# A change to a kernel

A Trainium2 kernel in raw Bass. Each change is traced through the code before it is run; then its result is given, and at the end why.

## The inputs

From the reference program:

~~~python
kernel_name = 'mk_gnn_ffn_d1_gnn_r16_0338d9'
~~~

The reference program's inputs, by name, type and shape:

~~~text
x: float32 [625, 768]
src: int32 [20000]
dst: int32 [20000]
L0_gnn_W1: float32 [768, 1024]
L0_gnn_a_src1: float32 [4, 256]
L0_gnn_a_dst1: float32 [4, 256]
L0_gnn_b1: float32 [1024]
L0_gnn_g1: float32 [1024]
L0_gnn_be1: float32 [1024]
L0_gnn_Wr1: float32 [768, 1024]
L0_gnn_br1: float32 [1024]
L0_gnn_W2: float32 [1024, 768]
L0_gnn_a_src2: float32 [1, 768]
L0_gnn_a_dst2: float32 [1, 768]
L0_gnn_b2: float32 [768]
L0_gnn_g2: float32 [768]
L0_gnn_be2: float32 [768]
L0_gnn_Wr2: float32 [1024, 768]
L0_gnn_br2: float32 [768]
L0_ffn_ln1_g: float32 [768]
L0_ffn_ln1_b: float32 [768]
L0_ffn_ln2_g: float32 [768]
L0_ffn_ln2_b: float32 [768]
L0_ffn_Wq: float32 [12, 768, 64]
L0_ffn_Wk: float32 [12, 768, 64]
L0_ffn_Wv: float32 [12, 768, 64]
L0_ffn_Wp: float32 [768, 768]
L0_ffn_bp: float32 [768]
L0_ffn_Wg: float32 [768, 8]
L0_ffn_W1: float32 [8, 768, 3072]
L0_ffn_b1: float32 [8, 3072]
L0_ffn_W2: float32 [8, 3072, 768]
L0_ffn_b2: float32 [8, 768]
~~~

## The kernel

This version passes the check below. Parts that the changes do not touch are left out, as marked.

~~~python
from contextlib import ExitStack
import concourse.bass as bass
from concourse import mybir
F32, F16, I32, U32 = mybir.dt.float32, mybir.dt.float16, mybir.dt.int32, mybir.dt.uint32
ACT = mybir.ActivationFunctionType
ALU = mybir.AluOpType
AX_X = mybir.AxisListType.X
BIG = 1e30
BANK = 512
SLOT = 2 * BANK
SLOTS = 4
def item_plan(T, HEADS, FH, FC):
    plan = [(("edges",), "D"), (("bounds",), "D")]
# ... lines 14 to 49 left out
    for t in range(T + 3):
        if t < T:
            plan.append((("proj", t), "D"))
        if 2 <= t < T + 2:
# ... lines 54 to 61 stand in the diff
                   W1, b1, W2, b2, out):
    N, D = x.shape
    NE = src.shape[0]
    P = 125
    T = N // P
    HEADS, HID = g_as1.shape
    HC = HEADS * HID
    FH, _, HS = Wq.shape
    E, _, DF = W1.shape
    KD, KH = D // 128, HC // 128
    FC = FH * HS // 128
# ... lines 73 to 77 left out
    C, CW = 6, DF // 6
    CK = CW // 128
    assert CW == BANK and C % 2 == 0
    BR = 128
    NB = T + E - 1
    assert BR * T >= N
    plan = item_plan(T, HEADS, FH, FC)
    item = {name: n for n, (name, _) in enumerate(plan)}
# ... lines 86 to 95 stand in the diff
        SW = 6144
        area = ctx.enter_context(nc.sbuf_tensor("area", [128, 6 * SW], F32))
        TW, XW, CWD = KH * (N + 1), T * D, T * N
        low = ctx.enter_context(nc.sbuf_tensor("low", [128, TW + 2 * XW + CWD], F32))
        psum = ctx.enter_context(nc.psum_tensor("psum", [128, SLOTS * SLOT], F32))
        def A(slot, at, n, parts=128):
            return area[0:parts, slot * SW + at:slot * SW + at + n]
        def v3(ap, a):
            return ap.rearrange("p (a b) -> p a b", a=a)
        T_ = low[:, 0:TW]
        X_ = low[0:P, TW:TW + XW]
        S_ = low[0:P, TW + XW:TW + 2 * XW]
# ... lines 108 to 111 left out
        total = v3(S_, T)
# ... lines 113 to 126 left out
        zero16 = A(2, 3869, BANK // 2).bitcast(F16)
# ... lines 128 to 157 left out
        ROWS = 5
        abuf = [low[0:P, TW + 2 * XW + i * N:TW + 2 * XW + (i + 1) * N] for i in range(ROWS)]
        attT = [[v3(A(4, at + part * T * 64, T * 64, P).bitcast(F16), T) for part in range(2)]
# ... lines 161 to 167 stand in the diff
        w1_s = [[v3(A(c, q * W1W, W1W).bitcast(F16), KD) for q in range(2)] for c in range(C)]
        w2_s = [[v3(A(c, 2 * W1W + q * W2W, W2W).bitcast(F16), CK) for q in range(2)] for c in range(C)]
        RING = 6
        raw = [low[:, at + q * W1W:at + (q + 1) * W1W] for at in (TW, TW + 2 * XW, TW + XW) for q in range(2)]
        assert W1W == W2W and 2 * W1W + D <= XW and 2 * W1W <= CWD
        y_o = low[:, TW + 2 * W1W:TW + 2 * W1W + D]
        xt = T_[:, 0:D]
# ... lines 175 to 185 left out
        U = len(UNITS)
# ... lines 187 to 194 left out
        smalls = ctx.enter_context(nc.sbuf_tensor("smalls", [128, 528], F32))
        carved = [0]
        def small(parts, *shape, dt=F32):
            n = 1
            for k in shape:
                n *= k
            v = smalls[0:parts, carved[0]:carved[0] + n]
            carved[0] += n
            assert carved[0] <= 528
            if dt is not F32:
                v = v.bitcast(dt)
            return v3(v, shape[0]) if len(shape) == 2 else v
        ident, ones = small(128, 128), small(128, 128)
        stats, mv = small(P, T, 12), small(P, T, 2)
        rstd, half = small(P, T), small(P, T)
        a_src, a_dst = small(P, T, HEADS), small(P, T, HEADS)
        big = small(P, 1)
# ... lines 212 to 228 stand in the diff
            v = A(2, at2[0], n, parts)
            at2[0] += n
            assert at2[0] <= SW
            return v3(v, shape[0]) if len(shape) == 2 else v
        lg, sel, cum = scratch(P, T, E), scratch(P, T, E), scratch(P, T + 1, E)
        tmx, pos_f = scratch(P, T), scratch(P, T)
        iota8, desc8, zero8 = scratch(P, E), scratch(P, E), scratch(P, E)
        nblk, nblk_sum, start, active, active_sum, order, base8, junk8 = (scratch(P, E) for _ in range(8))
        block_no, match, prod, tab_f = scratch(1, NB), scratch(1, NB, E), scratch(1, NB, E), scratch(1, 4, NB)
# ... lines 238 to 245 stand in the diff
        edges_in, rows1_in, rows2_in = sem("edges_in"), sem("rows1_in"), sem("rows2_in")
        arows1_in, arows2_in, x2_in, small_in = sem("arows1_in"), sem("arows2_in"), sem("x2_in"), sem("small_in")
        w1g_in, wr1g_in, w2g_in, wr2g_in = sem("w1g_in"), sem("wr1g_in"), sem("w2g_in"), sem("wr2g_in")
        wq_in, wk_in, wv_in, wp_in, late_in = sem("wq_in"), sem("wk_in"), sem("wv_in"), sem("wp_in"), sem("late_in")
# ... lines 250 to 252 left out
        step = sem("step")
# ... lines 254 to 262 left out
        ln_done = {n: sem(f"ln_{n}") for n in ("x0", "n1", "n2")}
        row_ok, pair_ok, neg_ok, exp_ok, prob_ok = (sem(n) for n in ("row_ok", "pair_ok", "neg_ok", "exp_ok", "prob_ok"))
        epi_a, epi_b, epi_c = sem("epi_a"), sem("epi_b"), sem("epi_c")
        summed = sem("summed")
        b2_high, b1_high, b1_ok = sem("b2_high"), sem("b1_high"), sem("b1_ok")
        zeroed = sem("zeroed")
        weights_split = sem("weights_split")
        g_high, g_low = sem("g_high"), sem("g_low")
        w_high, w_low = sem("w_high"), sem("w_low")
# ... lines 272 to 278 stand in the diff
        turned_ok = sem("turned_ok")
        xt_in, xt_used, xtT, ht_ok = sem("xt_in"), sem("xt_used"), sem("xtT"), sem("ht_ok")
# ... lines 281 to 288 stand in the diff
            return psum[0:parts, s * SLOT:s * SLOT + n]
        def free(pe, name):
            if item[name] >= SLOTS:
                who, n = emptied[item[name] - SLOTS]
                pe.wait_ge(act_emptied if who == "A" else dve_emptied, n)
        def done(eng, name):
            eng.wait_ge(made, item[name] + 1)
        def was_emptied(eng, name):
            who, n = emptied[item[name]]
            eng.wait_ge(act_emptied if who == "A" else dve_emptied, n)
        def tview(name, k, n, parts=128):
            return v3(place(name, k * 128, parts), k)[:, :, 0:n]
        def bcast(row, parts):
            return bass.AP(tensor=row.tensor, offset=row.offset, ap=[[0, parts], [1, row.shape[0]]])
        def spread(ap, shape, keep):
            steps = [[0, shape[1]], [0, shape[2]]]
# ... lines 305 to 311 stand in the diff
            wait_split(eng, a, unit_of[w, c, 1])
        HALVES = (slice(0, 64), slice(64, 128))
        AHEAD, PER_STEP = 3, U // (C + 2)
        assert U % (C + 2) == 0
        def slice_(convert, a, b, k):
            for u in range(k * PER_STEP, (k + 1) * PER_STEP):
# ... lines 318 to 325 stand in the diff
                a = eng.value_load(tab[0:1, 1, bass.ds(b, 1)], min_val=0, max_val=E - 1)
                is_first = eng.value_load(tab[0:1, 2, bass.ds(b, 1)], min_val=0, max_val=1)
                new_next = eng.value_load(tab[0:1, 3, bass.ds(b, 1)], min_val=0, max_val=1)
                SPLIT = C + 2 - AHEAD
                with eng.If(is_first > 0):
                    for s_ in range(SPLIT):
                        block_steps(b, e, s_)
                        slice_(convert, a, b, s_ + AHEAD)
                with eng.Else():
                    for s_ in range(SPLIT):
                        block_steps(b, e, s_)
                with eng.If(new_next > 0):
                    for s_ in range(SPLIT, C + 2):
                        block_steps(b, e, s_)
                        slice_(convert, a + 1, b + 1, s_ - SPLIT)
                with eng.Else():
                    for s_ in range(SPLIT, C + 2):
                        block_steps(b, e, s_)
                block_end(b)
        block = ctx.enter_context(nc.Block())
        @block.sync
        def _(sp):
            sp.dma_start(edge_i[:, 0, :], src.rearrange("(g n) -> g n", g=G)).then_inc(edges_in, 16)
            sp.dma_start(edge_i[:, 1, :], dst.rearrange("(g n) -> g n", g=G)).then_inc(edges_in, 16)
            for t in range(T):
                for r0, r1 in ((0, 112), (112, P)):
                    sp.dma_start(tok[r0:r1, t, :], x[t * P + r0:t * P + r1, :]).then_inc(x_in[t], 16)
            sp.dma_start(w1_g, g_W1.rearrange("(k p) n -> p k n", p=128)).then_inc(w1g_in, 16)
            sp.dma_start(wr1_g, g_Wr1.rearrange("(k p) n -> p k n", p=128)).then_inc(wr1g_in, 16)
            for r, a in zip(row_a, (g_as1, g_ad1)):
                sp.dma_start(r, bcast(a.rearrange("h c -> (h c)"), P)).then_inc(arows1_in, 16)
            for n, a in (("br1", g_br1), ("b1", g_b1), ("g1", g_g1), ("be1", g_be1)):
                sp.dma_start(row1[n], bcast(a, P)).then_inc(rows1_in, 16)
# ... lines 359 to 361 left out
            sp.dma_start(wg_s[:, :, :], Wg.rearrange("(k p) e -> p k e", p=128)).then_inc(small_in, 16)
            done(sp, ("count", T - 1))
            sp.dma_start(v3(staged, KH), g_W2.rearrange("(k p) n -> p k n", p=128)).then_inc(w2g_in, 16)
            sp.wait_ge(g_low, 1)
            sp.dma_start(v3(staged, KH), g_Wr2.rearrange("(k p) n -> p k n", p=128)).then_inc(wr2g_in, 16)
            sp.wait_ge(epi_c, T)
            for n, a in (("br2", g_br2), ("b2", g_b2), ("g2", g_g2), ("be2", g_be2)):
                sp.dma_start(row2[n], bcast(a, P)).then_inc(rows2_in, 16)
            for r, a in zip(row_a2, (g_as2, g_ad2)):
                sp.dma_start(r, bcast(a.rearrange("h c -> (h c)"), P)).then_inc(arows2_in, 16)
# ... lines 372 to 375 left out
            sp.wait_ge(g_low, 2)
            load_heads(staged[:, 0:KD * D], Wv, wv_in)
            done(sp, ("agg", 2, T - 1))
            for t in range(T):
                sp.dma_start(total[:, t, :], x[t * P:(t + 1) * P, :]).then_inc(x2_in, 16)
            sp.wait_ge(w_low, 1)
            load_heads(staged[:, 0:KD * D], Wq, wq_in)
            sp.wait_ge(epi_b, 2 * T)
            load_heads(wk_staged, Wk, wk_in)
            done(sp, ("KT", FC - 1))
            for q, half_ in enumerate(wp_staged):
# ... lines 387 to 399 stand in the diff
                is_first = sp.value_load(tab[0:1, 2, bass.ds(b, 1)], min_val=0, max_val=1)
# ... lines 401 to 407 stand in the diff
                            wait_split(sp, a, u - RING + U, -1)
                        if w == 1:
                            half_chunk = W1[bass.ds(e, 1), q * D // 2:(q + 1) * D // 2, c * CW:(c + 1) * CW]
# ... lines 411 to 415 left out
        def _(pool):
            n = [0]
            def link(ins):
                n[0] += 1
                ins.then_inc(pstep, 1)
                pool.wait_ge(pstep, n[0])
            link(pool.memset(ones, 0.0))
            link(pool.affine_select(out=ident, in_=ones, compare_op=ALU.not_equal, fill=1.0, base=0,
                                    pattern=[[-1, 128]], channel_multiplier=1))
# ... lines 425 to 428 left out
            link(pool.iota(iota16[:, 0:N], pattern=[[1, N]], base=0, channel_multiplier=0,
                           allow_small_or_imprecise_dtypes=True))
            link(pool.iota(first_node, pattern=[[P, T]], base=0, channel_multiplier=0,
                           allow_small_or_imprecise_dtypes=True))
            link(pool.iota(g_i[:, 0:1], pattern=[[1, 1]], base=1, channel_multiplier=1,
                           allow_small_or_imprecise_dtypes=True))
            pool.iota(g_i[:, 1:2], pattern=[[1, 1]], base=G, channel_multiplier=-1,
                      allow_small_or_imprecise_dtypes=True).then_inc(consts, 1)
            norms = [0]
            def inverse_root(t0, t1):
                norms[0] += 1
                pool.wait_ge(var_ok, norms[0])
                link(pool.tensor_scalar(rstd[:, t0:t1], mv[:, t0:t1, 1], EPS, None, ALU.add))
# ... lines 442 to 458 stand in the diff
                link(pool.tensor_copy(high_low[0], whole))
                pool.tensor_tensor(high_low[1], whole, high_low[0], ALU.subtract).then_inc(weights_split, 1)
            inverse_root(0, T)
            pool.wait_ge(rows1_in, 64)
            for t in range(T):
                pool.wait_ge(epi_a, t + 1)
                link(pool.tensor_tensor(agg1[:, t, :], agg1[:, t, :], row1["g1"], ALU.mult))
                pool.tensor_tensor(agg1[:, t, :], agg1[:, t, :], row1["be1"], ALU.add).then_inc(epi_b, 1)
# ... lines 467 to 469 left out
            for t in range(T + 1):
                if t < T:
                    pool.wait_ge(epi_a, T + t + 1)
                    link(pool.tensor_tensor(agg2[:, t, :], agg2[:, t, :], row2["g2"], ALU.mult))
                    pool.tensor_tensor(agg2[:, t, :], agg2[:, t, :], row2["be2"], ALU.add).then_inc(epi_b, 1)
# ... lines 475 to 480 left out
            pool.memset(q_places[-1], 0.0).then_inc(zeroed, 1)
            pool.wait_ge(w_low, 3)
            link(pool.memset(causal, 0.0))
            link(pool.affine_select(out=causal[:, N - P:N], in_=causal[:, N - P:N], compare_op=ALU.is_ge, fill=-BIG,
                                    base=0, pattern=[[-1, P]], channel_multiplier=1))
            pool.wait_ge(hT_low, T)
            link(pool.memset(ones16, 1.0))
            link(pool.memset(before, 1.0))
# ... lines 489 to 494 stand in the diff
                      allow_small_or_imprecise_dtypes=True).then_inc(consts, 1)
            done(pool, ("QT", FC - 1))
            pool.memset(A(4, 0, 2 * T * 128, P), 0.0).then_inc(zeroed, 1)
# ... lines 498 to 536 stand in the diff
            last = [-1]
            def emptied_by(name, ins):
                assert plan[item[name]][1] == "A" and item[name] > last[0]
                last[0] = item[name]
                ins.then_inc(act_emptied, 1)
# ... lines 542 to 551 left out
            for d in range(T):
# ... lines 553 to 556 left out
                act.sem_inc(distance_ok[d], 1)
                act.sem_inc(src_act_ready[d], 1)
                with act.Fori(0, groups) as i:
                    act.wait_ge(src_act_ready[d], i + 1)
                    act.activation(distance[:, 0:N], iota16[:, 0:N], ACT.Abs, scale=-1.0,
                                   bias=eT[:, 0, J - 1, bass.ds(lo + i, 1)]).then_inc(distance_ok[d], 1)
                    act.wait_ge(distance_ok[d], i + 2)
                    act.sem_inc(act_turn, 1)
# ... lines 565 to 574 left out
            def graph_high(loaded, high_low):
                act.wait_ge(loaded, 16)
                act.activation(high_low[0], staged, ACT.Copy, scale=SCALE_UP).then_inc(g_high, 1)
            for layer, heads in ((1, HEADS), (2, 1)):
                if layer == 2:
                    graph_high(w2g_in, w2_parts)
                    for t in range(T):
# ... lines 582 to 585 left out
                        act.activation(h1T[0][:, :, t * P:(t + 1) * P], tview(("h1T", t), KH, P), ACT.Copy).then_inc(h1_high, 1)
# ... lines 587 to 625 left out
            for t in range(T):
# ... lines 627 to 637 left out
                act.activation(hT[0][:, :, t * P:(t + 1) * P], raw_, ACT.Copy).then_inc(hT_high, 1)
# ... lines 639 to 641 left out
            act.wait_ge(zeroed, 1)
# ... lines 643 to 650 left out
            for c in range(FC):
                done(act, ("KT", c))
                act.activation(KT[0][:, c, 0:N], place(("KT", c), N), ACT.Copy, scale=1.0 / SCALE_UP).then_inc(part_high, 1)
            n = T * FH
            act.wait_ge(zeroed, 2)
            for i in range(n + 3):
                if 2 <= i < n + 2:
# ... lines 658 to 661 left out
                    act.activation(attT[i % 2][0][:, 0:k, 0:P], tview(("attT", i - 2), k, P, P),
                                   ACT.Copy).then_inc(part_high, 1)
# ... lines 664 to 671 left out
            for t in range(T):
                done(act, ("OT", t))
                act.activation(OT[0][:, :, t * P:(t + 1) * P], tview(("OT", t), KD, P), ACT.Copy).then_inc(OT_high, 1)
# ... lines 675 to 681 stand in the diff
                    ins = act.activation(h2T[:, k, t * P:(t + 1) * P], tview(("h2T", t), KD, P)[:, k, :],
                                         ACT.Identity, scale=cols[:, 2, k:k + 1], bias=cols[:, 3, k:k + 1])
                emptied_by(("h2T", t), ins)
                if t >= 1:
                    copy(("gate", t - 1), lg[:, t - 1, :], place(("gate", t - 1), E, P))
            copy(("gate", T - 1), lg[:, T - 1, :], place(("gate", T - 1), E, P))
            act.wait_ge(routed, 1)
            act.sem_inc(hid_cp, 2)
# ... lines 690 to 698 stand in the diff
            def tokens_high(b):
                act.wait_ge(turned_ok, b + 1)
                act.wait_ge(hid_mm, b * C + C)
                act.activation(ht[0], turned, ACT.Copy).then_inc(hthi_ok, 1)
            def block_steps(b, e, s_):
                if s_ < C:
                    act.wait_ge(hid_mm, b * C + (C + s_ + 1))
# ... lines 706 to 717 stand in the diff
                    act.wait_ge(hid_used, b * C + (C + c - 1))
                    act.activation(hidT[c % 2][0], v3(psum[:, (2 + c % 2) * BANK:(3 + c % 2) * BANK], CK),
                                   ACT.Copy).then_inc(hidhi_ok, 1)
# ... lines 721 to 738 stand in the diff
            def link(ins):
                n[0] += 1
                ins.then_inc(step, 1)
                dve.wait_ge(step, n[0])
            last = [-1]
            def emptied_by(name, ins):
                assert plan[item[name]][1] == "D" and item[name] > last[0]
                last[0] = item[name]
                ins.then_inc(dve_emptied, 1)
# ... lines 748 to 773 left out
            dve.sem_inc(bounds_v, 1)
            done(dve, ("edges",))
            dve.tensor_reduce(vm, place(("edges",))[0:2 * T, BANK:BANK + G], AX_X, ALU.max).then_inc(bounds_v, 1)
# ... lines 777 to 810 left out
            for d in range(T):
# ... lines 812 to 815 left out
                with dve.Fori(0, groups) as i:
                    dve.wait_ge(oh_used[d], i + 1)
                    dve.sem_inc(dve_turn, 1)
# ... lines 819 to 831 left out
                dve.tensor_tensor(diag, diag, ident[0:P, 0:P], ALU.add).then_inc(counted, 1)
# ... lines 833 to 840 left out
            def graph_attention(layer, heads, width, agg, bias_row):
                n_, before_ = heads * T, 0 if layer == 1 else HEADS * T
                source_diagonals(layer, 0)
                for i in range(n_ + 3):
# ... lines 845 to 863 left out
                    if i >= 3:
                        dve.wait_ge(inverted, g - 2)
                        h, t = divmod(i - 3, T)
                        q = slice((g - 3) % 4, (g - 3) % 4 + 1)
                        done(dve, ("agg", layer, i - 3))
                        emptied_by(("agg", layer, i - 3), dve.scalar_tensor_tensor(
# ... lines 870 to 876 stand in the diff
            variance(agg1, HC)
            for t in range(T):
                normal(agg1[:, t, :], agg1[:, t, :], t).then_inc(epi_a, 1)
            def graph_low(n, high_low):
                dve.wait_ge(g_high, n)
                dve.scalar_tensor_tensor(out=high_low[1], in0=staged, scalar=SCALE_UP, in1=high_low[0], op0=ALU.mult,
                                         op1=ALU.subtract).then_inc(g_low, 1)
            graph_low(1, w2_parts)
            for t in range(T):
# ... lines 886 to 889 left out
                dve.scalar_tensor_tensor(out=res1[:, t, :], in0=agg1[:, t, :], scalar=0.0, in1=res1[:, t, :],
                                         op0=ALU.max, op1=ALU.add).then_inc(epi_c, 1)
# ... lines 892 to 906 left out
            def weights_low(n, whole, high_low):
                dve.wait_ge(w_high, n)
                dve.scalar_tensor_tensor(out=high_low[1], in0=whole, scalar=SCALE_UP, in1=high_low[0], op0=ALU.mult,
                                         op1=ALU.subtract).then_inc(w_low, 1)
            def hT_lows(t):
                dve.wait_ge(hT_high, t + 1)
                columns = slice(t * P, (t + 1) * P)
                dve.tensor_tensor(hT[1][:, :, columns], v3(hT_raw[t % 2], KD), hT[0][:, :, columns],
                                  ALU.subtract).then_inc(hT_low, 1)
# ... lines 916 to 944 left out
            for c in range(FC):
# ... lines 946 to 948 left out
                for q, rows in enumerate(HALVES):
                    hi_, lo_ = QT[2 * c + q]
                    ins = dve.scalar_tensor_tensor(
# ... lines 952 to 960 left out
            dve.wait_ge(zeroed, 2)
# ... lines 962 to 990 left out
            for t in range(T):
                columns = slice(t * P, (t + 1) * P)
                dve.wait_ge(OT_high, t + 1)
# ... lines 994 to 1000 stand in the diff
            dve.wait_ge(late_in, LATE)
            for t in range(T):
                done(dve, ("proj", t))
                emptied_by(("proj", t), dve.scalar_tensor_tensor(
                    out=tok[:, t, :], in0=place(("proj", t), D, P), scalar=1.0 / SCALE_UP, in1=tok[:, t, :],
                    op0=ALU.mult, op1=ALU.add))
                was_emptied(dve, ("proj", t))
                link(dve.tensor_tensor(tok[:, t, :], tok[:, t, :], bp_row, ALU.add))
                variance(tok, D, t, t + 1)
# ... lines 1010 to 1017 stand in the diff
            link(dve.tensor_reduce(tmx, sel, AX_X, ALU.max))
            dve.tensor_tensor(sel16, sel, by_token(tmx), ALU.is_equal).then_inc(sel_ok, 1)
            dve.tensor_tensor(sel, sel, by_token(tmx), ALU.is_equal).then_inc(sel_ok, 1)
            done(dve, ("rank",))
            emptied_by(("rank",), dve.tensor_copy(cum, v3(place(("rank",), (T + 1) * E, P), T + 1)))
# ... lines 1023 to 1032 left out
            link(dve.tensor_tensor(order, active_sum, active, ALU.subtract))
            link(dve.tensor_scalar(base8, start, float(BR), None, ALU.mult))
            for t in range(T):
# ... lines 1036 to 1047 stand in the diff
            link(dve.tensor_tensor(prod, over(block_no, 1), over(start, 2), ALU.is_equal))
            link(dve.tensor_tensor(prod, prod, match, ALU.mult))
            link(dve.tensor_reduce(tab_f[:, 2, :], prod, AX_X, ALU.add))
            link(dve.tensor_copy(tab_f[:, 3, NB - 1:NB], zero8[0:1, 0:1]))
# ... lines 1052 to 1063 stand in the diff
                high_, low_ = unit_parts(u)
                dve.wait_ge(high_ok, a * U + (u + 1))
                dve.tensor_tensor(low_, raw_view(u), high_, ALU.subtract).then_inc(low_ok, 1)
# ... lines 1067 to 1072 left out
            def tokens_low(b):
                dve.wait_ge(hthi_ok, b + 1)
                dve.tensor_tensor(ht[1], turned, ht[0], ALU.subtract).then_inc(ht_ok, 1)
            def first_tokens(b):
                turn_in(b)
                tokens_low(b)
            def block_steps(b, e, s_):
                if s_ == 3:
                    turn_in(b + 1)
                if 1 <= s_ <= C:
                    c = s_ - 1
                    dve.wait_ge(hidhi_ok, b * C + (c + 1))
                    dve.tensor_tensor(hidT[c % 2][1], v3(psum[:, (2 + c % 2) * BANK:(3 + c % 2) * BANK], CK),
                                      hidT[c % 2][0], ALU.subtract).then_inc(hid_relu, 1)
                    if c == C - 1:
# ... lines 1088 to 1094 stand in the diff
            expert_blocks(dve, low_part, first_tokens, block_steps, block_end)
        @block.tensor
        def _(pe):
# ... lines 1098 to 1105 left out
            def product(name, k, left, right, width, parts):
                free(pe, name)
                at = 0
                while at < width:
                    w = min(BANK, width - at)
                    for q in range(k):
                        ins = pe.matmul(place(name)[0:parts, at:at + w], left(q), right(q)[:, at:at + w],
                                        start=(q == 0), stop=(q == k - 1))
                    at += w
                ins.then_inc(made, 1)
# ... lines 1116 to 1121 left out
            pe.transpose(out_e[0:2 * T, BANK:BANK + G], v_b, ident[0:G, 0:G]).then_inc(made, 1)
            pe.wait_ge(bounds_v, 2)
            pe.transpose(place(("bounds",))[0:1, 0:2 * T], vm, ident[0:2 * T, 0:2 * T]).then_inc(made, 1)
            for t in range(T):
                pe.wait_ge(ln_done["x0"], t + 1)
# ... lines 1127 to 1129 left out
            for d in range(T):
                pe.sem_inc(oh_used[d], AHEAD_G)
# ... lines 1132 to 1237 left out
            for t in range(T + 3):
# ... lines 1239 to 1241 left out
                if 2 <= t < T + 2:
                    pe.wait_ge(ln_done["n2"], t - 1)
# ... lines 1244 to 1247 left out
            pe.wait_ge(sel_ok, 1)
            free(pe, ("rank",))
            for t in range(T + 1):
                for q in range(min(t + 1, T)):
                    ins = pe.matmul(place(("rank",))[0:P, t * E:(t + 1) * E],
# ... lines 1253 to 1267 stand in the diff
            pe.sem_inc(hid_mm, C)
            pe.sem_inc(hid_used, C)
            def turn_tokens(b):
                pe.wait_ge(xt_in, b * 16 + 16)
                for k in range(KD):
                    ins = pe.transpose(psum[:, 6 * BANK + k * BR:6 * BANK + (k + 1) * BR],
# ... lines 1274 to 1280 stand in the diff
                def first_product(c):
                    if c == 0:
                        pe.wait_ge(ht_ok, b + 1)
                    wait_chunk(pe, a, 1, c)
                    pe.wait_ge(hid_cp, b * C + (c + 1))
# ... lines 1286 to 1293 left out
                def turn_hidden(c):
                    pe.wait_ge(hid_cp, b * C + (c + 3))
                    pe.wait_ge(hid_relu, b * C + (c + 1))
# ... lines 1297 to 1299 left out
                    ins.then_inc(hid_tr, 1)
                def second_product(c):
                    wait_chunk(pe, a, 2, c)
# ... lines 1303 to 1315 stand in the diff
                    if s_ < C:
                        first_product(s_)
                    if 1 <= s_ <= C:
# ... lines 1319 to 1347 left out
~~~

## The check

Each version is built for the chip and then run in the instruction-level simulator with its race detector on. The run must end, and the outputs must be finite and agree with the reference within bounds. A version can fail by a data race, a semaphore race, a deadlock, NaN or inf, wrong values, a read of memory that it has not written, or a refusal by the build. The simulator fills memory that was never written with NaN and refuses most reads of bytes that still belong to an earlier tile. The race detector takes semaphore waits and drains, with what follows from them, as order. Queue order serves between TensorE's matmuls and transposes, except in the row-tile case below; on another engine it does not order a compute instruction's write after an earlier compute instruction's read, whatever the distance. It also counts as data races, when nothing orders them, two engines on one PSUM bank and 32-partition quadrant, reads included; two matmuls from different row tiles of one tiling mode into one bank and quadrant; and two Pool instructions in which different Q7 cores both read or both write the same 16 partitions, the cores being counted from each operand's start partition. A wait on an engine's compute instruction covers its earlier compute instructions. Most reads of SBUF or PSUM bytes last written under another tensor's name are refused, padding included.

## Change 1, to the kernel above

~~~diff
--- before.py
+++ after.py
@@ -54,8 +54,7 @@
             plan.append((("h2T", t - 2), "A"))
         if t >= 3:
             plan.append((("gate", t - 3), "A"))
-    plan += [(("rank",), "D"), (("selT",), "D")]
-    plan += [(("b2sum", t), "D") for t in range(T)]
+    plan += [(("rank",), "D"), (("ids",), "D")]
     return plan
 def gnn_moe_kernel(nc, x, src, dst, g_W1, g_as1, g_ad1, g_b1, g_g1, g_be1, g_Wr1, g_br1, g_W2, g_as2, g_ad2,
                    g_b2, g_g2, g_be2, g_Wr2, g_br2, ln1_g, ln1_b, ln2_g, ln2_b, Wq, Wk, Wv, Wp, bp, Wg,
@@ -86,10 +85,10 @@
     emptied = []
     for n, (_, who) in enumerate(plan):
         emptied.append((who, sum(w == who for _, w in plan[:n + 1])))
-    hs_dram = nc.dram_tensor("sorted_tokens", [(NB + 2) * BR, D], F32, kind="Internal").ap()
-    ts_dram = nc.dram_tensor("sorted_totals", [(NB + 2) * BR, D], F32, kind="Internal").ap()
-    is_dram = nc.dram_tensor("sorted_ids", [(NB + 2) * BR, 1], I32, kind="Internal").ap()
-    NOWHERE = 1 << 20
+    n2_dram = nc.dram_tensor("token_rows", [N, D], F32, kind="Internal").ap()
+    total_dram = nc.dram_tensor("total_rows", [N, D], F32, kind="Internal").ap()
+    NOWHERE = 2048
+    assert N < NOWHERE
     with ExitStack() as ctx:
         def sem(name):
             return ctx.enter_context(nc.semaphore(name))
@@ -161,7 +160,7 @@
                 for at in (0, T * 128)]
         n2 = v3(A(5, 0, T * D, P), T)
         h2T = v3(A(4, 0, KD * N), KD)
-        b2_s = A(2, 4096, D, E)
+        b2_rows = A(2, 4096, D, 64 + E)
         b1_rows = A(3, 2 * KW + N + D + P + QW + 1, CW, 112)
         assert 2 * KW + N + D + P + QW + 1 + CW <= SW and E * C == 48
         W1W, W2W = KD * CW // 2, CK * D // 2
@@ -212,17 +211,14 @@
         negm, rsum, rinv = small(P, 4), small(P, 4), small(P, 4)
         cols = small(128, 4, KD)
         wg_s = small(128, KD, E)
-        pos_i = small(P, T, dt=U32)
-        token_id = small(P, T, dt=I32)
-        ids = small(128, 1, dt=U32)
+        token_id = small(P, T)
         tab = small(1, 4, NB, dt=I32)
         nblocks = small(1, 1, dt=I32)
         at3 = 4096 + 2 * N + 4 * J * G
         g_i, mm_s, v_b = A(3, at3, 2, G), A(3, at3 + 2, 2, G), A(3, at3 + 4, 2 * T, G)
         first_node, touches = A(3, at3 + 14, T, G), A(3, at3 + 19, T, G)
         vm, rr, ri = A(3, at3 + 24, 1, 2 * T), A(3, at3 + 25, 2 * T, 1), A(3, at3 + 35, 2 * T, 1).bitcast(I32)
-        nowhere = A(3, at3 + 45, NB + 2).bitcast(I32)
-        assert at3 + 45 + NB + 2 <= SW
+        assert at3 + 45 <= SW
         at2 = [5120]
         def scratch(parts, *shape):
             n = shape[0] * (shape[1] if len(shape) == 2 else 1)
@@ -238,8 +234,16 @@
         before = A(3, 2 * KW + N + D, PP // 2, P).bitcast(F16)[:, 0:P]
         ones16 = scratch(P, PP // 2).bitcast(F16)[:, 0:P]
         sel16 = v3(scratch(P, T * E // 2).bitcast(F16), T)
-        selT = A(2, 0, T * 64).bitcast(F16)
-        b2_parts = [A(2, T * 64 + q * D // 2, D // 2).bitcast(F16) for q in range(2)]
+        reached, here = scratch(P, T, NB + 1), scratch(P, T, NB)
+        first_rows, row_in, block_of = scratch(P, NB + 1), scratch(P, T), scratch(P, T)
+        iota128 = scratch(P, 64).bitcast(F16)
+        here16 = v3(scratch(P, T * NB // 2).bitcast(F16), T)
+        ids_f = scratch(128, NB)
+        row_hot = v3(A(2, 0, T * 64, P).bitcast(F16), T)
+        b2_parts = T_[0:112, 3760:3760 + D // 2].bitcast(F16)
+        ids_all = T_[:, 3760 + D // 2:3760 + D // 2 + NB + 3].bitcast(U32)
+        ids_now, ids_next = (T_[:, k:k + 1].bitcast(U32) for k in (3760 + D // 2 + NB + 3, 3760 + D // 2 + NB + 4))
+        assert KD * (N + 1) <= 3760 and 3760 + D // 2 + NB + 5 <= 4400
         b1_parts = T_[0:112, 4400:4400 + CW // 2].bitcast(F16)
         b1_pick = T_[0:112, 4400 + CW // 2:4400 + CW // 2 + E * C // 2].bitcast(F16)
         x_in = [sem(f"x_in{t}") for t in range(T)]
@@ -272,7 +276,7 @@
         h1_high, hT_high, hT_low, OT_high = sem("h1_high"), sem("hT_high"), sem("hT_low"), sem("OT_high")
         inverted = sem("inverted")
         sc_exp, part_high = sem("sc_exp"), sem("part_high")
-        y1_ok, routed, padded, scattered = sem("y1_ok"), sem("routed"), sem("padded"), sem("scattered")
+        y1_ok, routed, n2_out, total_out = sem("y1_ok"), sem("routed"), sem("n2_out"), sem("total_out")
         raw_in = [sem(f"raw_in{q}") for q in range(RING)]
         high_ok, low_ok = sem("high_ok"), sem("low_ok")
         hthi_ok = sem("hthi_ok")
@@ -281,8 +285,8 @@
         hid_mm, hid_cp, hid_tr, hid_relu, hid_used = (sem(n) for n in ("hid_mm", "hid_cp", "hid_tr", "hid_relu", "hid_used"))
         hidhi_ok = sem("hidhi_ok")
         y_cp, y_out, rest_in = sem("y_cp"), sem("y_out"), sem("rest_in")
-        tokens_drained, go = sem("tokens_drained"), sem("go")
-        ids_scattered, totals_scattered = sem("ids_scattered"), sem("totals_scattered")
+        go = sem("go")
+        spots_ok, ids_ok, ids_copied = sem("spots_ok"), sem("ids_ok"), sem("ids_copied")
         sel_ok = sem("sel_ok")
         def place(name, n=SLOT, parts=128):
             s = item[name] % SLOTS
@@ -305,7 +309,8 @@
             steps[keep - 1] = [1, shape[keep]]
             return bass.AP(tensor=ap.tensor, offset=ap.offset, ap=[[ap.ap[0][0], shape[0]], *steps])
         PARTS = ((0, 0), (0, 1), (1, 0))
-        LATE = 16 * (2 + 2 * C + 2)
+        LATE = 16 * (3 + 2 * C + 2)
+        ROWS_OUT = 32 * T
         def wait_split(eng, a, u, back_=0):
             eng.wait_ge(low_ok, a * U + (1 + back_) * U + u + 1)
         def wait_chunk(eng, a, w, c):
@@ -318,8 +323,9 @@
                 convert(a, b, u)
         def expert_blocks(eng, convert, first_tokens, block_steps, block_end):
             blocks = eng.value_load(nblocks[0:1, 0:1], min_val=1, max_val=NB)
+            slice_(convert, 0, 0, 0)
             first_tokens(0)
-            for k in range(AHEAD):
+            for k in range(1, AHEAD):
                 slice_(convert, 0, 0, k)
             with eng.Fori(0, blocks) as b:
                 e = eng.value_load(tab[0:1, 0, bass.ds(b, 1)], min_val=0, max_val=E - 1)
@@ -387,13 +393,20 @@
                 sp.dma_start(v3(half_, KD // 2), Wp[q * D // 2:(q + 1) * D // 2, :].rearrange("(k p) n -> p k n", p=128))\
                     .then_inc(wp_in, 16)
             sp.dma_start(bp_row, bcast(bp, P)).then_inc(late_in, 16)
-            sp.dma_start(b2_s, b2).then_inc(late_in, 16)
+            for p0 in (0, 64):
+                sp.dma_start(b2_rows[p0:p0 + E, :], b2).then_inc(late_in, 16)
             for p0, chunks in ((0, C), (E * C, 2), (64, C)):
                 for c in range(chunks):
                     sp.dma_start(b1_rows[p0 + c * E:p0 + (c + 1) * E, :], b1[:, c * CW:(c + 1) * CW]).then_inc(late_in, 16)
+            for t in range(T):
+                sp.wait_ge(ln_done["n2"], t + 1)
+                for r0, r1 in ((0, 112), (112, P)):
+                    sp.dma_start(n2_dram[t * P + r0:t * P + r1, :], n2[r0:r1, t, :]).then_inc(n2_out, 16)
+                sp.wait_ge(summed, t + 1)
+                for r0, r1 in ((0, 112), (112, P)):
+                    sp.dma_start(total_dram[t * P + r0:t * P + r1, :], total[r0:r1, t, :]).then_inc(total_out, 16)
             sp.wait_ge(routed, 1)
             blocks = sp.value_load(nblocks[0:1, 0:1], min_val=1, max_val=NB)
-            sp.wait_ge(summed, T)
             with sp.Fori(0, blocks) as b:
                 e = sp.value_load(tab[0:1, 0, bass.ds(b, 1)], min_val=0, max_val=E - 1)
                 a = sp.value_load(tab[0:1, 1, bass.ds(b, 1)], min_val=0, max_val=E - 1)
@@ -401,7 +414,7 @@
                 with sp.If(is_first > 0):
                     for u, (w, c, q) in enumerate(UNITS):
                         if u == 4:
-                            sp.wait_ge(totals_scattered, 16 * T)
+                            sp.wait_ge(total_out, ROWS_OUT)
                         if u >= RING:
                             wait_split(sp, a, u - RING)
                         else:
@@ -442,17 +455,6 @@
                 pool.tensor_tensor(rstd[:, t0:t1], rstd[:, t0:t1], half[:, t0:t1], ALU.pow).then_inc(rstd_ok, 1)
             for t in range(T):
                 inverse_root(t, t + 1)
-            pool.wait_ge(wr1g_in, 16)
-            zeros = zero16.bitcast(F32)
-            zsrc = bass.AP(tensor=zeros.tensor, offset=zeros.offset, ap=[[zeros.ap[0][0], 128], [0, NB + 2], [1, 256]])
-            for rows in (hs_dram, ts_dram):
-                for c in range(0, D, 256):
-                    pool.dma_start(rows.rearrange("(q p) n -> p q n", p=BR)[:, :, c:c + 256],
-                                   zsrc).then_inc(padded, 16)
-            link(pool.iota(token_id, pattern=[[P, T]], base=0, channel_multiplier=1))
-            link(pool.memset(ids, NOWHERE))
-            link(pool.memset(nowhere, NOWHERE))
-            pool.dma_start(is_dram.rearrange("(p q) n -> p (q n)", p=BR), nowhere).then_inc(padded, 16)
             def split(loaded, n, whole, high_low):
                 pool.wait_ge(loaded, n)
                 link(pool.tensor_scalar(whole, whole, SCALE_UP, None, ALU.mult))
@@ -489,6 +491,14 @@
             link(pool.affine_select(out=before, in_=before, compare_op=ALU.is_gt, fill=0.0,
                                     base=0, pattern=[[1, P]], channel_multiplier=-1))
             link(pool.memset(zero8, 0.0))
+            link(pool.memset(ids_all, NOWHERE))
+            link(pool.memset(ids_now, NOWHERE))
+            link(pool.iota(token_id, pattern=[[P, T]], base=-NOWHERE, channel_multiplier=1,
+                           allow_small_or_imprecise_dtypes=True))
+            link(pool.iota(first_rows, pattern=[[BR, NB + 1]], base=0, channel_multiplier=0,
+                           allow_small_or_imprecise_dtypes=True))
+            link(pool.iota(iota128, pattern=[[1, 128]], base=0, channel_multiplier=0,
+                           allow_small_or_imprecise_dtypes=True))
             link(pool.iota(block_no, pattern=[[1, NB]], base=0, channel_multiplier=0, allow_small_or_imprecise_dtypes=True))
             link(pool.iota(iota8, pattern=[[1, E]], base=0, channel_multiplier=0, allow_small_or_imprecise_dtypes=True))
             pool.iota(desc8, pattern=[[-1, E]], base=E, channel_multiplier=0,
@@ -498,39 +508,53 @@
             for q in range(2):
                 rows = slice(q * KD * D // 2, (q + 1) * KD * D // 2)
                 split(wp_in, 32, wp_staged[q], [part[:, rows] for part in wp_parts])
-            done(pool, ("OT", 0))
-            pool.memset(A(2, 0, T * 64 + D), 0.0).then_inc(zeroed, 1)
+            pool.memset(b2_parts, 0.0).then_inc(zeroed, 1)
             for t in range(T):
                 inverse_root(t, t + 1)
-            pool.wait_ge(padded, 32 * (D // 256) + 16)
-            pool.wait_ge(ln_done["n2"], T)
-            pool.wait_ge(routed, 1)
-            for t in range(T):
-                pool.indirect_dma_start(hs_dram, bass.IndirectOffsetOnAxis(ap=pos_i[:, t:t + 1], axis=0),
-                                        n2[:, t, :], None).then_inc(scattered, 16)
-            for t in range(T):
-                pool.indirect_dma_start(is_dram, bass.IndirectOffsetOnAxis(ap=pos_i[:, t:t + 1], axis=0),
-                                        token_id[:, t:t + 1], None).then_inc(ids_scattered, 16)
-            was_emptied(pool, ("b2sum", T - 1))
-            for t in range(T):
-                pool.indirect_dma_start(ts_dram, bass.IndirectOffsetOnAxis(ap=pos_i[:, t:t + 1], axis=0),
-                                        total[:, t, :], None).then_inc(totals_scattered, 16)
-            pool.wait_ge(scattered, 16 * T)
+            done(pool, ("proj", T - 1))
+            link(pool.memset(xt, 0.0))
             pool.wait_ge(summed, T)
             link(pool.memset(y_o, 0.0))
+            def fetch_tokens(column, copies):
+                pool.tensor_copy(ids_next, column).then_inc(ids_copied, 1)
+                pool.wait_ge(ids_copied, copies)
+                pool.sem_inc(go, 1)
+                pool.indirect_dma_start(xt, None, n2_dram, bass.IndirectOffsetOnAxis(ap=ids_next, axis=0),
+                                        bounds_check=N - 1, oob_is_err=False).then_inc(xt_in, 16)
+            def fetch_rest(column, copies):
+                pool.tensor_copy(ids_now, column).then_inc(ids_copied, 1)
+                pool.wait_ge(ids_copied, copies)
+                pool.sem_inc(go, 1)
+                pool.indirect_dma_start(y_o, None, total_dram, bass.IndirectOffsetOnAxis(ap=ids_now, axis=0),
+                                        bounds_check=N - 1, oob_is_err=False).then_inc(rest_in, 16)
             def send_rows():
-                pool.indirect_dma_start(out, bass.IndirectOffsetOnAxis(ap=ids, axis=0), y_o, None,
+                pool.indirect_dma_start(out, bass.IndirectOffsetOnAxis(ap=ids_now, axis=0), y_o, None,
                                         bounds_check=N - 1, oob_is_err=False).then_inc(y_out, 16)
+            pool.wait_ge(n2_out, ROWS_OUT)
+            pool.wait_ge(ids_ok, 1)
+            fetch_tokens(ids_all[:, 1:2], 1)
+            pool.wait_ge(routed, 1)
             blocks = pool.value_load(nblocks[0:1, 0:1], min_val=1, max_val=NB)
+            pool.wait_ge(total_out, ROWS_OUT)
+            pool.wait_ge(ht_ok, 1)
+            fetch_tokens(ids_all[:, 2:3], 2)
             with pool.Fori(0, blocks) as b:
                 pool.wait_ge(y_cp, b + 1)
                 pool.sem_inc(go, 1)
                 send_rows()
+                pool.wait_ge(y_out, b * 16 + 16)
+                pool.sem_inc(go, 1)
+                fetch_rest(ids_all[:, bass.ds(b + 1, 1)], b * 2 + 3)
+                pool.wait_ge(ht_ok, b + 2)
+                pool.sem_inc(go, 1)
+                fetch_tokens(ids_all[:, bass.ds(b + 3, 1)], b * 2 + 4)
             blocks = pool.value_load(nblocks[0:1, 0:1], min_val=1, max_val=NB)
             pool.wait_ge(y_cp, blocks + 1)
             pool.sem_inc(go, 1)
             send_rows()
             pool.wait_ge(y_out, blocks * 16 + 16)
+            pool.sem_inc(go, 1)
+            pool.wait_ge(xt_in, blocks * 16 + 32)
             pool.sem_inc(go, 1)
         @block.scalar
         def _(act):
@@ -675,7 +699,9 @@
             act.wait_ge(late_in, LATE)
             act.activation(b1_parts, b1_rows, ACT.Copy).then_inc(b1_high, 1)
             act.wait_ge(zeroed, 3)
-            act.activation(b2_parts[0][0:E], b2_s, ACT.Copy).then_inc(b2_high, 1)
+            for p0 in (0, 64):
+                ins = act.activation(b2_parts[p0:p0 + E], b2_rows[p0:p0 + E], ACT.Copy)
+            ins.then_inc(b2_high, 1)
             for t in range(T):
                 done(act, ("h2T", t))
                 for k in range(KD):
@@ -690,9 +716,9 @@
             def high_part(a, b, u):
                 w, c, q = UNITS[u]
                 if c == C - 1:
-                    act.wait_ge(scattered, 16 * T)
+                    act.wait_ge(n2_out, ROWS_OUT)
                 if c == 2:
-                    done(act, ("b2sum", T - 1))
+                    was_emptied(act, ("ids",))
                 act.wait_ge(raw_in[u % RING], a * (U // RING * 16) + (u // RING + 1) * 16)
                 act.wait_ge(hid_mm if w == 1 else hid_used, b * C + (c + 1))
                 act.activation(unit_parts(u)[0], raw_view(u), ACT.Copy).then_inc(high_ok, 1)
@@ -706,12 +732,6 @@
                     act.wait_ge(hid_tr, b * C + (s_ + 1))
                     act.activation(hid[s_ % 2], psum[:, (s_ % 2) * BANK:(s_ % 2 + 1) * BANK],
                                    ACT.Relu).then_inc(hid_cp, 1)
-                if s_ == 4:
-                    act.wait_ge(ids_scattered, 16 * T)
-                    act.wait_ge(totals_scattered, 16 * T)
-                    act.wait_ge(y_out, b * 16 + 16)
-                    act.dma_start(y_o, ts_dram[bass.ds(b * BR, BR), :]).then_inc(rest_in, 16)
-                    act.dma_start(ids, is_dram.bitcast(U32)[bass.ds(b * BR, BR), :]).then_inc(rest_in, 16)
                 if 1 <= s_ <= C:
                     c = s_ - 1
                     act.wait_ge(hid_tr, b * C + (c + 3))
@@ -721,18 +741,8 @@
                 if s_ == C:
                     tokens_high(b + 1)
             def block_end(b):
-                act.wait_ge(ht_ok, b + 2)
-                act.dma_start(xt, hs_dram[bass.ds(b * BR + 2 * BR, BR), :]).then_inc(xt_in, 16)
-            act.wait_ge(scattered, 16 * T)
-            act.dma_start(xt, hs_dram[0:BR, :]).then_inc(xt_in, 16)
-            def first_tokens(b):
-                tokens_high(b)
-                act.wait_ge(ht_ok, b + 1)
-                act.dma_start(xt, hs_dram[BR:2 * BR, :]).then_inc(xt_in, 16)
-            expert_blocks(act, high_part, first_tokens, block_steps, block_end)
-            blocks = act.value_load(nblocks[0:1, 0:1], min_val=1, max_val=NB)
-            act.wait_ge(xt_in, blocks * 16 + 32)
-            act.sem_inc(tokens_drained, 1)
+                pass
+            expert_blocks(act, high_part, tokens_high, block_steps, block_end)
         @block.vector
         def _(dve):
             n = [0]
@@ -870,7 +880,6 @@
                             out=agg[:, t, h * width:(h + 1) * width], in0=place(("agg", layer, i - 3), width, P),
                             scalar=rinv[:, q], in1=bias_row[:, h * width:(h + 1) * width], op0=ALU.mult, op1=ALU.add))
                 was_emptied(dve, ("agg", layer, n_ - 1))
-            dve.wait_ge(padded, 32 * (D // 256) + 16)
             dve.wait_ge(rows1_in, 64)
             dve.wait_ge(absent_ok, T)
             graph_attention(1, HEADS, HID, agg1, row1["b1"])
@@ -994,7 +1003,7 @@
                 emptied_by(("OT", t), dve.tensor_tensor(OT[1][:, :, columns], tview(("OT", t), KD, P),
                                                         OT[0][:, :, columns], ALU.subtract))
             dve.wait_ge(b2_high, 1)
-            link(dve.tensor_tensor(b2_parts[1][0:E], b2_s, b2_parts[0][0:E], ALU.subtract))
+            dve.tensor_tensor(b2_parts[64:64 + E], b2_rows[64:64 + E], b2_parts[64:64 + E], ALU.subtract).then_inc(b1_ok, 1)
             dve.wait_ge(b1_high, 1)
             dve.tensor_tensor(b1_parts[64:112], b1_rows[64:112], b1_parts[64:112], ALU.subtract).then_inc(b1_ok, 1)
             dve.tensor_tensor(b1_pick, ident[0:112, 0:E * C], ident[0:112, 64:112], ALU.add).then_inc(b1_ok, 1)
@@ -1010,8 +1019,8 @@
                 normal(n2[:, t, :], tok[:, t, :], t).then_inc(ln_done["n2"], 1)
                 dve.tensor_tensor(total[:, t, :], total[:, t, :], tok[:, t, :], ALU.add).then_inc(summed, 1)
             was_emptied(dve, ("gate", T - 1))
-            def by_token(ap):
-                return bass.AP(tensor=ap.tensor, offset=ap.offset, ap=[ap.ap[0], [1, T], [0, E]])
+            def by_token(ap, n=E):
+                return bass.AP(tensor=ap.tensor, offset=ap.offset, ap=[ap.ap[0], [1, T], [0, n]])
             link(dve.tensor_reduce(tmx, lg, AX_X, ALU.max))
             link(dve.tensor_tensor(sel, lg, by_token(tmx), ALU.is_equal))
             link(dve.tensor_tensor(sel, sel, spread(desc8, (P, T, E), 2), ALU.mult))
@@ -1036,12 +1045,22 @@
                 link(dve.tensor_tensor(cum[:, t, :], cum[:, t, :], base8, ALU.add))
                 link(dve.tensor_tensor_reduce(junk8, cum[:, t, :], sel[:, t, :], 1.0, 0.0, ALU.mult, ALU.add,
                                               pos_f[:, t:t + 1]))
-            link(dve.tensor_copy(pos_i, pos_f))
+            link(dve.tensor_tensor(reached, by_token(pos_f, NB + 1), spread(first_rows, (P, T, NB + 1), 2), ALU.is_ge))
+            link(dve.tensor_reduce(block_of, reached[:, :, 1:NB + 1], AX_X, ALU.add))
+            link(dve.scalar_tensor_tensor(out=row_in, in0=block_of, scalar=float(-BR), in1=pos_f, op0=ALU.mult, op1=ALU.add))
+            for t in range(T):
+                dve.tensor_scalar(row_hot[:, t, :], iota128, row_in[:, t:t + 1], None, ALU.is_equal)
+            link(dve.tensor_tensor(here, reached[:, :, 0:NB], reached[:, :, 1:NB + 1], ALU.subtract))
+            dve.tensor_tensor(here16, here, by_token(token_id, NB), ALU.mult).then_inc(spots_ok, 1)
             def over(ap, keep):
                 return spread(ap, (1, NB, E), keep)
             link(dve.tensor_tensor(match, over(block_no, 1), over(start, 2), ALU.is_ge))
             link(dve.tensor_tensor(prod, over(block_no, 1), over(nblk_sum, 2), ALU.is_lt))
             link(dve.tensor_tensor(match, match, prod, ALU.mult))
+            done(dve, ("ids",))
+            emptied_by(("ids",), dve.tensor_scalar(ids_f, place(("ids",), NB), float(NOWHERE), None, ALU.add))
+            was_emptied(dve, ("ids",))
+            dve.tensor_copy(ids_all[:, 1:NB + 1], ids_f).then_inc(ids_ok, 1)
             for q, what in enumerate((iota8, order)):
                 link(dve.tensor_tensor(prod, match, over(what, 2), ALU.mult))
                 link(dve.tensor_reduce(tab_f[:, q, :], prod, AX_X, ALU.add))
@@ -1052,12 +1071,6 @@
             link(dve.tensor_copy(tab_f[:, 3, 0:NB - 1], tab_f[:, 2, 1:NB]))
             link(dve.tensor_copy(tab, tab_f))
             dve.tensor_copy(nblocks, nblk_sum[0:1, E - 1:E]).then_inc(routed, 1)
-            done(dve, ("selT",))
-            emptied_by(("selT",), dve.tensor_copy(v3(selT, T)[0:E, :, 0:P], tview(("selT",), T, P, E)))
-            for t in range(T):
-                done(dve, ("b2sum", t))
-                dve.wait_ge(summed, T)
-                emptied_by(("b2sum", t), dve.tensor_tensor(total[:, t, :], place(("b2sum", t), D, P), total[:, t, :], ALU.add))
             dve.sem_inc(hid_relu, 2)
             dve.sem_inc(low_ok, U)
             def low_part(a, b, u):
@@ -1088,7 +1101,7 @@
                         tokens_low(b + 1)
             def block_end(b):
                 dve.wait_ge(hid_used, b * C + 2 * C)
-                dve.wait_ge(rest_in, b * 32 + 32)
+                dve.wait_ge(rest_in, b * 16 + 16)
                 dve.tensor_tensor(v3(y_o, 2), v3(psum[:, 4 * BANK:6 * BANK], 2)[:, :, 0:D // 2], v3(y_o, 2),
                                   ALU.add).then_inc(y_cp, 1)
             dve.sem_inc(y_cp, 1)
@@ -1253,15 +1266,11 @@
                                     before if q == t else ones16, sel16[:, q, :],
                                     start=(q == 0), stop=(q == min(t, T - 1)))
             ins.then_inc(made, 1)
-            free(pe, ("selT",))
-            pe.wait_ge(sel_ok, 2)
-            for t in range(T):
-                ins = pe.transpose(place(("selT",))[0:E, t * 128:t * 128 + P], sel[:, t, :], ident[0:P, 0:P])
+            free(pe, ("ids",))
+            pe.wait_ge(spots_ok, 1)
+            for t in range(T):
+                ins = pe.matmul(place(("ids",), NB), row_hot[:, t, :], here16[:, t, :], start=(t == 0), stop=(t == T - 1))
             ins.then_inc(made, 1)
-            was_emptied(pe, ("selT",))
-            for t in range(T):
-                product(("b2sum", t), 2, lambda k: selT[:, t * 128:t * 128 + P], lambda k: b2_parts[k], D, P)
-            was_emptied(pe, ("b2sum", T - 1))
             pe.wait_ge(routed, 1)
             blocks = pe.value_load(nblocks[0:1, 0:1], min_val=1, max_val=NB)
             pe.sem_inc(hid_tr, 2)
@@ -1274,7 +1283,7 @@
                                        xt[:, k * 128:(k + 1) * 128], ident)
                 ins.then_inc(xt_used, 1)
             turn_tokens(0)
-            pe.wait_ge(b1_ok, 2)
+            pe.wait_ge(b1_ok, 3)
             with pe.Fori(0, blocks) as b:
                 e = pe.value_load(tab[0:1, 0, bass.ds(b, 1)], min_val=0, max_val=E - 1)
                 a = pe.value_load(tab[0:1, 1, bass.ds(b, 1)], min_val=0, max_val=E - 1)
@@ -1303,13 +1312,17 @@
                     pe.wait_ge(hid_relu, b * C + (c + 3))
                     if c == 0:
                         pe.wait_ge(y_cp, b + 1)
+                        for q in range(2):
+                            pe.matmul(psum[:, (4 + q) * BANK:(4 + q) * BANK + D // 2],
+                                      b1_pick[:, bass.ds(e, 1)].broadcast_to([112, BR]),
+                                      b2_parts[:, q * D // 2:(q + 1) * D // 2], start=True, stop=False)
                     for j in range(CK):
                         for x_, w_ in PARTS:
                             for q in range(2):
                                 ins = pe.matmul(psum[:, (4 + q) * BANK:(4 + q) * BANK + D // 2],
                                                 hidT[c % 2][x_][:, j, :],
                                                 w2_s[c][w_][:, j, q * D // 2:(q + 1) * D // 2],
-                                                start=(c == 0 and j == 0 and x_ + w_ == 0),
+                                                start=False,
                                                 stop=(c == C - 1 and j == CK - 1 and x_ == 1))
                     ins.then_inc(hid_used, 1)
                 for s_ in range(C + 2):
~~~

### Trace

1. Hunks in order.
- Plan: `selT`, `b2sum` items replaced by `ids`.
- DRAM: `n2_dram`, `total_dram` [N, D]; `NOWHERE = 2048`.
- `b2_rows` on 72 partitions; `token_id` now F32; `pos_i`, `ids`, `nowhere` gone.
- New scratch in area slot 2: `reached`, `here`, `first_rows`, `row_in`, `block_of`, `iota128`, `here16`, `ids_f`; `row_hot` at A(2,0); `b2_parts`, `ids_all`, `ids_now`, `ids_next` in `T_` from 3760.
- Semaphores `n2_out`, `total_out`, `spots_ok`, `ids_ok`, `ids_copied`; `LATE` one DMA larger; `ROWS_OUT`.
- `expert_blocks`: slice 0 before `first_tokens`.
- SP: two `b2` loads, stores of `n2` and `total`; `summed` wait removed.
- Pool: padding removed, new memsets and iotas, gathers replace scatters.
- ACT: two `b2` copies, new waits, its DMAs removed.
- DVE: `padded` wait removed, `b2` low part, one-hot build, `ids` evacuation, `rest_in` count.
- PE: `ids` matmuls, `b1_ok` 3, bias matmul opening banks 4 and 5.

2. Numbers. `first_node` spans at3+14 to at3+19, so T = 5, N = 625. `E * C == 48` gives E = 8, NB = 12, U = 24, PER_STEP = 3. `assert KD * (N + 1) <= 3760` and the six transposes into banks 6 and 7 fit D = 768, KD = 6. ROWS_OUT = 160.

3. Counts.
- `late_in`: bp 1, b2 2, b1 6+2+6 = 17 DMAs; LATE = 16·(3+12+2) = 272. Agrees.
- `n2_out`, `total_out`: 2 DMAs × 5 tiles × 16 = 160, waited only at the full 160.
- `b1_ok`: three DVE increments, PE waits 3.
- `ids_copied`: 1, 2 before the loop, then 3,4 at b=0, 5,6 at b=1, as the waits say.
- `rest_in`: each gather follows `y_out` ≥ 16b+16, which follows `y_cp` ≥ b+1, so one is in flight; DVE waits 16b+16.
- `xt_in`: gather b+2 follows `ht_ok` ≥ b+2, total 16·blocks+32, the final wait.

4. Space. New scratch: 65+60+13+5+5+64+30+12 = 254 floats. Old: lg 40, sel 40, cum 48, 10, 24, 64, then 12+96+96+48, ones16 63, sel16 20: 561. Sum 815 floats = 3260 bytes of 4096. In `T_`: `b2_parts` 3760–4144, `ids_all` 4144–4159, `ids_now` 4159, `ids_next` 4160; below 4400.

5. Values of `ids`. A token at position 300 gives `reached` = 1,1,1,0,…; `block_of` = 2; `row_in` = 44; `here` is one at block 2. `token_id` lies in −2048…−1424, exact in fp16. The matmul leaves token−2048 in filled rows and 0 elsewhere; adding 2048 gives the token or 2048 > N−1, which `bounds_check` skips. Column k of `ids_all` is block k−1; b+3 at b = 11 is 14, the last of 15 columns. The first `send_rows` uses `ids_now` = 2048 everywhere and writes nothing.

6. `row_hot` writes carry no increment; `spots_ok` sits on a later DVE instruction, and a wait covers the earlier ones. Their inputs are linked. `row_hot` replaces `selT` at A(2,0); the old Pool memset behind `done(pool, ("OT", 0))` is gone, but DVE reaches this point after `done(dve, ("proj", t))`, later than every OT matmul. All 128 columns are written.

7. Do the new Pool constants overwrite live data? They stand behind `hT_low` ≥ T and before `then_inc(consts, 1)`, `first_rows` and `iota128` in the scratch range where `ones16`, `zero8`, `iota8` are written at the same point. DVE reads them after `rstd_ok`, which Pool raises later still. For `ids_all` and `b2_parts` in `T_` the earlier tenants of 3760–4161 are in left-out lines; the assert keeps them above `hT`.

8. Pool against Pool. `ids_now`, `ids_next`, `ids_all`, `xt`, `y_o` all start at partition 0. `b2_parts` memset (partitions 0–111) is unlinked but disjoint in bytes from what follows. `ids_now` is overwritten after `y_out`, so the scatter's index read is complete; `ids_next` after `ht_ok` ≥ b+2, which follows the previous gather through PE's `xt_in` wait. `ids_all` memset precedes DVE's write through `rstd_ok`.

9. Bias. `b1_pick` column e is one on partitions e and 64+e. `b2_parts` holds the high part on 0–7, the low part on 64–71 after the in-place subtraction (both inputs start at 64), zeros elsewhere by `zeroed` ≥ 3. The old path added `b2sum` unscaled and `block_end` adds banks 4, 5 unscaled, so the scale agrees. `start=True` once per bank, each q has its own bank, behind `y_cp` ≥ b+1. K = 112 against K = 128 uses the same full-row tile that the `b1_pick` use implies; that line is left out.

10. The removed `zeroed` source had `done(pool, ("OT", 0))`; ACT's wait for 3 now depends on `split(wp_in…)` only, no cycle.

11. `raw` against `total` and `tok`. W1W = 1536; raw 0,1 lie in `X_` (tok), raw 2,3 in the count area, raw 4,5 in `S_`. `u == 4` waits `total_out` 160, closing `S_`. `sp.wait_ge(summed, T)` is removed, but the store loop waits `summed` ≥ 5 at t = 4, closing `X_`. `y_o` memset waits `summed` ≥ T.

12. `xt` memset, `T_[:, 0:768]`, behind `done(pool, ("proj", T-1))`. If OT lives in `T_`, its last reader is proj; ACT and DVE writes precede it. The gather follows the link. Skipped rows read zeros, so no NaN.

13. Weight slots overwritten by `high_part`. Slot 5 (`n2`): `n2_out` 160; PE's h2T reads precede `routed`, which ACT waits. Slot 2 (`row_hot`, `here16`, `ids_f`, tables): `was_emptied(act, ("ids",))` covers the matmuls. Does it cover DVE's later reads of `ids_f`, `match`, `tab_f`? Slot 2 is filled to 4·1536 = 6144, over the scratch; ACT waited `routed` ≥ 1, raised by DVE's last such instruction. DVE's own low writes follow `high_ok`, hence `routed` too. `b2_rows` reads precede it as well.

14. PSUM after the removed `was_emptied(pe, ("b2sum", T-1))`. PE waits `routed`, raised after DVE's `ids` evacuation and `rank`; ACT's gate copies precede through `was_emptied(dve, ("gate", T-1))`. `turn_tokens(0)` is therefore clear.

15. Removed `dve.wait_ge(padded…)`. It kept later writes off `zero16` while DMAs read it; those DMAs are gone. It also carried `wr1g_in` to DVE, an input PE consumes; its wait is left out.

16. Deadlock? Prologue: ACT slice 0 needs raw 0–2, issued by SP after `routed` with `low_ok` ≥ u−6+24+1 ≤ 24 met by the initial 24. `tokens_high(0)` needs gather 0, issued after `n2_out`, `ids_ok`. Loop b: `fetch_rest` needs `y_cp` b+1 and then `y_out` 16b+16; `ht_ok` b+2 comes at s_ = 6 of block b, needing gather b+1, already issued; `block_end(b)` needs `rest_in`, issued before that wait. No cycle. A block with `new_next` false changes none of this.

17. Build. New forms: gathers with `bounds_check`, Pool `tensor_copy` of U32 at a register offset, F32→U32 copy on DVE as `pos_i` had, fp16 `here16` at a 4-byte start (30 floats), no casting DMA. The Trainium skill does not say whether the index check holds for gathers; it is the same argument the scatter takes.

18. Weighing. No count, wait or operand in the printed lines fails. The riskiest new access is the overwrite of `ids_next` while a gather reads it, closed by `pool.wait_ge(ht_ok, b + 2)`; next is the early memset of `T_` 3760–4161, whose earlier tenants are unseen. The version is expected to pass, with a data race as the likeliest alternative.

Verdict before the run: it passes the check (chance of passing: 66 in 100).

### Result

The version failed with a data race.

~~~text
RaceCondition: Single-core race (core 0)
READ(smalls) without proper synchronization with prior op WRITE(smalls) which is DVE instruction #1064, but this READ is only synchronized with DVE instructions through #1063.
Prior Instruction I-4138 : DVE TensorCopy wait:S[step]>=126 out=[dt.int32@smalls_set+514:[[528, 1], [1, 1]]] in=[dt.float32@area_set+17585:[[36864, 1], [1, 1]]]  update:S[routed]++1
Current Instruction I-4143 : DVE TensorLoad out=[R[DVE_tmp_load_smalls_4142]] in=[dt.int32@smalls_set+514:[[528, 1], [1, 1]]] 
~~~

## Trying a fix

The message pairs two DVE accesses to `smalls` at offset 514. I-4138, DVE instruction #1064, is `dve.tensor_copy(nblocks, nblk_sum[0:1, E - 1:E])`, which raises `routed`; its `S[step]>=126` orders only what came before it. I-4143 is the `value_load` of `nblocks` at the head of `expert_blocks`, ordered only through #1063. Between them DVE now only runs `sem_inc` on `hid_relu` and `low_ok`. Before the change DVE evacuated `selT` after this copy, PE waited for that with `was_emptied(pe, ("selT",))`, and DVE then waited for the `b2sum` products, so the order came back through `made`. Deleting the `selT` and `b2sum` lines on DVE set the fault off. DVE needs its own wait on `routed`, as SP, Pool, ACT and PE each have. Placed right after the copy, it covers `nblocks`, `tab` and all earlier DVE work.

~~~diff
--- before.py
+++ after.py
@@ -1072,4 +1072,5 @@
             link(dve.tensor_copy(tab, tab_f))
             dve.tensor_copy(nblocks, nblk_sum[0:1, E - 1:E]).then_inc(routed, 1)
+            dve.wait_ge(routed, 1)
             dve.sem_inc(hid_relu, 2)
             dve.sem_inc(low_ok, U)
~~~

The wait covers #1064 and the copy into `tab`, so every later DVE load is ordered. `routed` is raised once by DVE itself before the wait, so no count changes and no deadlock arises. The remaining risk is a fault hidden behind this one: the unseen earlier tenants of `T_` 3760 to 4161, the bounded gathers, or the U32 column copies in the loop. The printed counts hold, so a pass is more likely than not. Chance of passing: 72 in 100.

The patched version passed the check.

The run confirms that DVE lacked an order between its `nblocks` copy and its own load; the patched version was not run on a chip. The patch cures the fault and gives up no part of the change, and the printed code shows no other place to mend. The cause's "DVE now only runs `sem_inc` on `hid_relu` and `low_ok`" is false: `dve.sem_inc(y_cp, 1)` stands there too.

## Why change 1 failed

The deciding rule comes from the check: semaphore waits and drains, with what follows from them, count as order. It grants queue order between TensorE's matmuls and transposes, except in the row-tile case, and the message shows that queue order does not order this read after a write on DVE.

A chip might be harmed (not run): the Trainium skill, "VectorE: DVE Perf Modes", reports stale reads between consecutive DVE operations without a semaphore; that a register load behaves likewise is inferred. A stale `nblocks` would give DVE a wrong trip count.

The trace in hindsight. No step visited DVE's own read of `nblocks`. Step 1 lists for DVE "`padded` wait removed, `b2` low part, one-hot build, `ids` evacuation, `rest_in` count" and omits the removed `selT`/`b2sum` block, so its waits were never listed. Step 14, "PSUM after the removed `was_emptied(pe, ("b2sum", T-1))`", took only PE's side. Steps 13 and 14 check `routed` for ACT and PE and never ask whether its producer needs a wait too before it loads `nblocks`. Step 18's "No count, wait or operand in the printed lines fails" is therefore false. Step 12's "Skipped rows read zeros" holds only for the first gather: `turned` is the same memory as `xt` and DVE writes all of it after each gather, so a row that a later gather skips keeps values of the previous block's `turned`, which are finite and are not sent out. The recounted numbers hold (272, 160, 254 + 561 = 815 floats). The trace named no second fault; the accesses step 18 called risky stand unchanged in the patched version, which passed the simulator.

To carry over. When a block is removed from an engine's stream, take the unlinked accesses before it and the conflicting ones after it, `value_load` in a shared helper included, and check whether the removed waits ordered them by a round trip through another engine. Raising a semaphore does not order the engine that raises it: before DVE reads what it wrote, it needs a wait on that write or on a later DVE compute instruction, a wait that follows from one of these, or a drain.
